# A change to a kernel

A Trainium2 kernel in Tile. Each change is traced through the code before it is run; then its result is given, and at the end why.

## The inputs

From the reference program:

~~~python
kernel_name = 'mk_hybrid_d2_jaxref_r8_bc2f41'
~~~

The reference program's inputs, by name, type and shape:

~~~text
L0_attn_a_x: float32 [4, 512, 128]
L0_attn_a_Wq: float32 [128, 128]
L0_attn_a_Wk: float32 [128, 128]
L0_attn_a_Wv: float32 [128, 128]
L0_attn_a_Wo: float32 [128, 128]
L0_attn_b_Wq: float32 [128, 128]
L0_attn_b_Wk: float32 [128, 128]
L0_attn_b_Wv: float32 [128, 128]
L0_attn_b_Wo: float32 [128, 128]
L0_attn_b_bo: float32 [128]
L0_attn_b_proj: float32 [16, 32, 8]
L0_ffn_gate_w: float32 [8, 128]
L0_ffn_w1: float32 [8, 128, 128]
L0_ffn_b1: float32 [8, 128]
L0_ffn_w2: float32 [8, 128, 128]
L0_ffn_b2: float32 [8, 128]
L0_ffn_w3: float32 [8, 128, 128]
L0_ffn_b3: float32 [8, 128]
L0_ffn_sw1: float32 [256, 128]
L0_ffn_sw2: float32 [256, 128]
L0_ffn_sw3: float32 [128, 256]
L1_attn_a_Wq: float32 [128, 512]
L1_attn_a_Wk: float32 [128, 512]
L1_attn_a_Wv: float32 [128, 512]
L1_attn_a_Wa: float32 [128, 512]
L1_attn_a_ba: float32 [512]
L1_attn_a_Wo: float32 [512, 128]
L1_attn_a_gamma: float32 [128]
L1_attn_a_beta: float32 [128]
L1_attn_b_wq: float32 [128, 128]
L1_attn_b_wk: float32 [128, 128]
L1_attn_b_wv: float32 [128, 128]
L1_attn_b_wo: float32 [128, 128]
L1_attn_b_gn_w: float32 [128]
L1_attn_b_gn_b: float32 [128]
L1_ffn_w_gate: float32 [352, 128]
L1_ffn_w_up: float32 [352, 128]
L1_ffn_w_down: float32 [128, 352]
~~~

## The kernel

This version passes the check below. Parts that the changes do not touch are left out, as marked.

~~~python
import collections
from contextlib import ExitStack, contextmanager, nullcontext
from types import SimpleNamespace
import numpy as np
import concourse.bass as bass
import concourse.tile as tile
from concourse import mybir
F32 = mybir.dt.float32
BF16 = mybir.dt.np(mybir.dt.bfloat16)
U32 = mybir.dt.uint32
AF = mybir.ActivationFunctionType
ALU = mybir.AluOpType
AX = mybir.AxisListType
P = 128
B, T = 4, 512
NT = B * T // P
J = T // P
H, DH = 16, 8
NG, HG = 4, 4
M = 32
E = 8
NH, DI = 8, 64
FF, NF, BLK = 352, 3, 16
# ... lines 24 to 30 left out
    own = np.zeros((P, NG, HG, DH + 1), f)
# ... lines 32 to 34 left out
    c["first"] = np.tile(np.arange(E, 0, -1, dtype=f), (P, 1))
    c["two"] = (r[:, None] // DI == np.arange(2)[None, :]).astype(f)
    lev = np.zeros((P, 6, 64), f)
    for l in range(6):
        right = r[(r >> l) & 1 == 1]
# ... lines 40 to 71 left out
def _arrange(**a):
# ... lines 73 to 81 left out
    o["bo"] = np.tile(a["L0_attn_b_bo"], (P, 1))
# ... lines 83 to 94 left out
def _bc(ap, n):
    return ap.unsqueeze(len(ap.shape)).to_broadcast(list(ap.shape) + [n])
def _over(ap, n):
    return ap.unsqueeze(1).to_broadcast([ap.shape[0], n] + list(ap.shape[1:]))
class Net:
    def __init__(self, ctx, tc, d):
        self.tc, self.nc, self.d = tc, tc.nc, d
        nc = self.nc
        self.acts = ctx.enter_context(tc.tile_pool(name="acts", bufs=1))
        self.stat = ctx.enter_context(tc.tile_pool(name="stat", bufs=2))
        self.psum = None
        self.X = self.acts.tile([P, NT, P], F32, tag="X", name="X")
        self.n = 0
        xv = d["x"].rearrange("(n p) d -> p n d", p=P)
        for b in range(B):
            nc.sync.dma_start(self.X[:, b * J:(b + 1) * J, :], xv[:, b * J:(b + 1) * J, :])
        self.k = {}
        self.load(self.acts, ("ident",))
# ... lines 113 to 116 left out
        self.ident = self.k["ident"]
        self.quantized = None
    @contextmanager
    def banks(self, single, pairs):
        pool = lambda name, bufs: self.tc.tile_pool(name=name, bufs=bufs, space=bass.MemoryType.PSUM)
        with ExitStack() as ctx:
# ... lines 123 to 133 stand in the diff
    def bank(self, shape=(P, T), pool=None, dtype=F32):
        return (pool or self.psum).tile(list(shape), dtype, tag="bank", name=self.nm("bank"))
    def new(self, pool, shape, tag, **kw):
        return pool.tile(list(shape), F32, tag=tag, name=self.nm(tag), **kw)
    def xb(self, b):
        return self.X[:, b * J:(b + 1) * J, :]
    def rstd(self, var, tag, pool=None):
        nc = self.nc
        r = self.new(pool or self.stat, var.shape, tag)
        v, t = (self.new(self.stat, var.shape, tag + n) for n in "vt")
        ts, tt = nc.gpsimd.tensor_scalar, nc.gpsimd.tensor_tensor
        nc.vector.tensor_scalar(v, var, 1e-5, None, ALU.add)
        nc.vector.tensor_scalar(r.bitcast(U32), v.bitcast(U32), 1, None, ALU.logical_shift_right)
        nc.vector.tensor_scalar(r.bitcast(U32), r.bitcast(U32), -1, 0x5f3759df, ALU.mult, ALU.add)
        for _ in range(3):
# ... lines 149 to 158 left out
    def centred(self, pool, b, mv, r, tag="xn"):
        xn = self.new(pool, [P, J, P], tag)
# ... lines 161 to 163 left out
    def normed(self, pool, b, tag="xn"):
        mv = self.new(self.stat, [P, J, 2], "mvb")
        self.moments(b, mv)
        return self.centred(pool, b, mv, self.rstd(mv[:, :, 1], "rstdb"), tag)
    def norm(self, src):
        nc = self.nc
        mv = self.new(self.stat, [P, NT, 2], "mv")
        for i in range(NT):
            st = self.new(self.stat, [P, 6], "bn", bufs=4)
            nc.vector.bn_stats(st, src(i))
            nc.vector.bn_aggr(mv[:, i, :], st)
        r = self.rstd(mv[:, :, 1], "rstd")
        def make(pool, b, tag):
            xn = self.new(pool, [P, J, P], tag)
            for j in range(J):
                i = b * J + j
                nc.vector.tensor_scalar(xn[:, j, :], src(i), mv[:, i, 0:1], r[:, i:i + 1], ALU.subtract, ALU.mult)
            return xn
        return make
    def transposed(self, pool, xn, tag, scale=None, bias=None, banks=None):
        nc = self.nc
        out = self.new(pool, [P, T], tag)
        ps = self.bank(pool=banks)
        for j in range(J):
            nc.tensor.transpose(ps[:, j * P:(j + 1) * P], xn[:, j, :], self.ident)
        if scale is None:
            nc.scalar.copy(out, ps)
        else:
            nc.scalar.activation(out, ps, AF.Identity, scale=scale, bias=bias)
        return out
    def xi(self, i):
        return self.X[:, i, :]
    def mm(self, out, lhsT, rhs, start=True, stop=True):
# ... lines 197 to 203 stand in the diff
        scale = float(np.float32(1.0) / np.sqrt(np.float32(DH)))
        by_query = (((0, 0), (1, P)), ((2, 0),), ((3, 0),))
        by_key = (((0, 0),), ((1, 0), (3, 3 * P)), ((2, 0),))
        ALL = range(HG)
        with ExitStack() as ctx:
            tp = lambda name, bufs: ctx.enter_context(self.tc.tile_pool(name="a_" + name, bufs=bufs))
            big, mid, pt = tp("big", 1), tp("mid", 2), tp("pt", 3)
            pair = lambda: self.pairs.tile([P, 2, T], F32, tag="pair", name=self.nm("pair"))
            norm = self.norm(self.xi)
            tops, qs, ks, vs = [], [], [], []
            for i in range(2):
                for of, shape, tag in ((tops, [P, J, P], "tops"), (qs, [P, NG, T], "qpad"), (ks, [P, NG, T], "kpad"),
                                       (vs, [P, J, H, 32], "vpad")):
                    t = self.new(big, shape, f"{tag}{i}")
# ... lines 218 to 221 left out
                    nc.vector.tensor_scalar(ks[i][:, G, :], ks[i][:, G, :], k["kone"], None, ALU.add)
            ots = {}
            def prepare(b):
                xs = self.transposed(mid, norm(mid, b, "xn"), "xnT")
# ... lines 226 to 237 left out
            def maxima(g, step):
                b, G = divmod(g, NG)
                q, kk, top = qs[b % 2], ks[b % 2], tops[g % 2]
# ... lines 241 to 262 left out
            def weigh(g, qm, step):
                b, G = divmod(g, NG)
                kk = ks[b % 2]
# ... lines 266 to 272 left out
                ws = []
# ... lines 274 to 289 left out
            def project(b):
                ot = ots.pop(b)
                mg = self.new(mid, [P, J, P], "mg")
                for half in range(2):
                    ps = pair()
                    for jj in range(2):
                        j = 2 * half + jj
                        for G in range(NG):
                            nc.tensor.transpose(ps[:, jj, G * P:(G + 1) * P], ot[:, G, j * P:(j + 1) * P], self.ident)
                    num = ps.rearrange("p j (h r) -> p j h r", r=32)
                    den = self.new(mid, [P, 2, H], "den")
                    nc.vector.tensor_scalar(den, num[:, :, :, DH], 1e-12, None, ALU.max)
                    nc.vector.reciprocal(den, den)
                    nc.vector.tensor_tensor(mg[:, 2 * half:2 * half + 2, :].rearrange("p j (h d) -> p j h d", d=DH),
                                            num[:, :, :, :DH], _bc(den, DH), ALU.mult)
                mT = self.transposed(mid, mg, "mT")
                ps = self.bank()
                for j in range(J):
                    self.mm(ps[:, j * P:(j + 1) * P], mT[:, j * P:(j + 1) * P], wo)
                self.add_x(b, ps)
            last = B * NG
            prepare(0)
            qm = None
            with self.tc.manual_schedule(engines={mybir.EngineType.PE}):
                for g in range(last + 1):
                    po, ws = None, None
                    for s in range(len(by_query)):
                        if g < last:
                            maxima(g, by_query[s])
                        if g:
                            now = weigh(g - 1, qm, by_key[s])
                            if ws is None:
                                po = self.bank()
                            else:
                                values(g - 1, po, ws, by_key[s - 1])
                            ws = now
                        if s == 0 and g > 1 and (g - 1) % NG == 0:
# ... lines 327 to 332 stand in the diff
                        nc.scalar.copy(ots[b][:, G, :], po)
# ... lines 334 to 357 stand in the diff
            tt(none, ps, b2, ALU.add)
            stt(none, none, -1.0, b3, ALU.mult, ALU.mult)
            ps = bank([E, P])
# ... lines 361 to 369 stand in the diff
                self.mm(ps[:, j, :], xnT[q][:, chunks[j]], gate)
# ... lines 371 to 383 stand in the diff
                tt(out, x, _bc(m, E), ALU.is_equal)
                tt(out, out, first, ALU.mult)
                red(m, out, ALU.max)
                tt(out, out, _bc(m, E), ALU.is_equal)
            pick(c, s)
            stt(t, c, -2.0, s, ALU.mult, ALU.add)
            pick(u, t)
            tt(c, c, u, ALU.add)
            tt(s, s, c, ALU.mult)
            w = part[q] = rt.tile([P, J, 3, E], mybir.dt.bfloat16, tag="part", name=self.nm("part"))
            nc.vector.tensor_copy(w[:, :, 0, :], s)
            tt(s, s, w[:, :, 0, :], ALU.subtract)
            nc.vector.tensor_copy(w[:, :, 1, :], s)
            tt(s, s, w[:, :, 1, :], ALU.subtract)
            nc.vector.tensor_copy(w[:, :, 2, :], s)
            nc.vector.tensor_scalar(c, c, -1.0, 1.0, ALU.mult, ALU.add)
            chosen[q] = c
        def by_expert(q):
# ... lines 402 to 416 stand in the diff
            nc.scalar.activation(h, p, AF.Tanh, scale=0.5, bias=hb)
            nc.gpsimd.tensor_scalar(h, h, 0.5, 0.5, ALU.mult, ALU.add)
            stt(h, p, b, h, ALU.add, ALU.mult)
# ... lines 420 to 426 stand in the diff
            tt(shares[q][:, c, :], silu(p1, 0.0, 0.0, through_tanh), p2, ALU.mult)
# ... lines 428 to 434 stand in the diff
            c = slice(e * P, (e + 1) * P)
# ... lines 436 to 442 stand in the diff
        def second(q, e, h, x3):
# ... lines 444 to 452 stand in the diff
        def total(q):
            py = bank()
            for c in range(2):
                for j in range(J):
                    self.mm(py[:, chunks[j]], shares[q][:, c, chunks[j]], sw3[:, chunks[c]], start=(c == j == 0), stop=False)
            for j in range(J):
                self.mm(py[:, chunks[j]], away[q][:, chunks[j]], c8, start=False, stop=False)
            for j in range(J):
                self.mm(py[:, chunks[j]], sums[q][:, chunks[j]], self.ident, start=False, stop=(j == J - 1))
            self.add_x(q % B, py)
# ... lines 463 to 468 stand in the diff
        A = DH + 1
        W = HG * A
        scale, eps = 1.0 / float(np.sqrt(DH)), 1e-6
        tp = lambda name, bufs: ctx.enter_context(self.tc.tile_pool(name="f_" + name, bufs=bufs))
        one, two, sm = tp("one", 1), tp("two", 2), tp("sm", 3)
        chunks = [slice(c * P, (c + 1) * P) for c in range(J)]
        tt, stt = nc.vector.tensor_tensor, nc.vector.scalar_tensor_tensor
        bank = lambda shape=(P, T): self.bank(shape, banks)
        def project(xs, w, tag):
            ps = bank()
            self.mm(ps, w, xs)
            z = self.new(one, [P, T], "z" + tag)
            nc.scalar.activation(z, ps, AF.Copy, scale=scale)
            ps = bank()
            for j in range(J):
                self.mm(ps[:, chunks[j]], xs[:, chunks[j]], w)
            zz, n = self.new(one, [P, J * H, DH], "zz"), self.new(two, [P, J * H], "n" + tag)
            nc.scalar.activation(zz.rearrange("p h d -> p (h d)"), ps, AF.Square, scale=scale)
            nc.vector.tensor_reduce(n, zz, AX.X, ALU.add)
            return z, n
        def feature(z, n, j, phi):
            ps = bank()
            self.mm(ps, z[:, chunks[j]], pb)
            xw = ps.rearrange("p (h m) -> p h m", m=M)
            top = self.new(sm, [P, H], "top")
            nc.vector.tensor_reduce(top, xw, AX.X, ALU.max)
            stt(top, n[:, j * H:(j + 1) * H], 0.5, top, ALU.mult, ALU.add)
# ... lines 496 to 509 stand in the diff
            for j in range(J):
# ... lines 511 to 532 stand in the diff
                    self.mm(ps[:, G * W:(G + 1) * W], fk[:, j, G * P:(G + 1) * P],
                            va[:, j, G * HG:(G + 1) * HG, :].rearrange("p h a -> p (h a)"),
                            start=(j == 0), stop=(j == J - 1))
            kv = self.new(one, [P, NG * W], "kv")
            tt(kv, ps, k["own"], ALU.mult)
            ft = {}
            def turn(j):
                ps = bank()
                for G in range(NG):
                    nc.tensor.transpose(ps[:, G * P:(G + 1) * P], fq[:, j, G * P:(G + 1) * P], self.ident)
                ft[j] = self.new(two, [P, T], "ft")
                nc.scalar.copy(ft[j], ps)
            mg = self.new(one, [P, J, P], "mg")
# ... lines 546 to 556 left out
            yield
            divide(0)
            divide(1)
            turn(2)
            turn(3)
            yield
            divide(2)
            divide(3)
            yield
            mT = self.transposed(one, mg, "mT", banks=banks)
            yield
            ps = bank()
            for j in range(J):
# ... lines 570 to 590 stand in the diff
            run = run.rearrange("p c t -> p (c t)")
            same = self.new(big, [P, P], "same")
            nc.gpsimd.memset(same, 0.0)
            for r in rows:
                nc.gpsimd.memset(same[r, r], 1.0)
            edge = self.new(big, [P, B, 2, NG, J], "edge")
            rn = self.new(big, [P, B, J, NG, 2], "rn")
            xs, D, KD = {}, {}, {}
            def gates(b, mid, banks=None):
                self.moments(b, mv[:, b])
                r = self.rstd(mv[:, b, :, 1], "rstdb")
                nc.gpsimd.tensor_copy(r1[:, b], r)
                v = self.new(self.stat, [P, J], "v2")
                nc.gpsimd.tensor_tensor(v, mv[:, b, :, 1], r, ALU.mult)
                nc.gpsimd.tensor_tensor(v, v, r, ALU.mult)
# ... lines 606 to 612 stand in the diff
                for p in range(NG):
                    ps = self.bank(pool=banks)
                    self.mm(ps, wa[:, p * P:(p + 1) * P], xs[b])
                    nc.scalar.activation(D[b][:, p, :], ps, AF.Exp, scale=-1.0, bias=nba[:, p:p + 1])
                    if p == 1:
                        yield
                nc.vector.tensor_scalar(D[b], D[b], 1e18, None, ALU.min)
                nc.scalar.activation(D[b], D[b], AF.Ln, bias=1.0)
                at = lambda t, i: t.rearrange("p g (c t) -> p g c t", t=P)[:, :, :, i]
                for p in range(NG):
                    nc.vector.tensor_tensor_scan(D[b][:, p, :], run, D[b][:, p, :], 0.0, ALU.mult, ALU.add)
                for h in range(2):
                    two = slice(2 * h, 2 * h + 2)
                    nc.gpsimd.tensor_copy(edge[:, b, 0, two], at(D[b][:, two, :], P // 2 - 1))
                    for p in (2 * h, 2 * h + 1):
                        c = D[b][:, p, :].rearrange("p (c t) -> p c t", t=P)
# ... lines 629 to 643 stand in the diff
            def norms(b, p, kk):
                for j in range(J):
# ... lines 646 to 732 stand in the diff
                tt(V[:, j, :].rearrange("p (h d) -> p h d", d=DI), ps.rearrange("p (h d) -> p h d", d=DI),
                   _bc(rn[:, b, j].rearrange("p q x -> p (q x)"), DI), ALU.mult)
            def project(b, pool, ot):
                res = self.centred(pool, b, mv[:, b], r1[:, b], "res")
                nc.gpsimd.tensor_tensor(self.xb(b), self.xb(b), res, ALU.add)
                ps = self.bank()
                for j in range(J):
                    for p in range(NG):
# ... lines 741 to 747 stand in the diff
                    self.chunked(arm, tp, D, KD, edge, same, tri, wq, xs, by_token, project)
            with choice.Else():
                with ExitStack() as arm, self.banks(8, 0):
                    self.closed(arm, tp, wq, wk, wa, xs, by_token, project)
    def chunked(self, arm, tp, D, KD, edge, same, tri, wq, xs, by_token, project):
        nc = self.nc
        tt = nc.vector.tensor_tensor
        rows = [slice(0, DI), slice(DI, P)]
        chunks = [slice(c * P, (c + 1) * P) for c in range(J)]
        once, two = tp(arm, "once", 1), tp(arm, "two", 2)
        ws = [self.new(once, [P, 2, T], f"w{i}") for i in range(3)]
        for w in ws:
            nc.gpsimd.memset(w, 0.0)
        done = 0
        def prepare(b, st):
# ... lines 763 to 774 left out
            def keys(p):
                ps = self.bank([P, J - 1, P])
                for c in range(J - 1):
                    nc.tensor.transpose(ps[:, c, :], KD[b][:, p, chunks[c]], self.ident)
                nc.scalar.copy(st["K"][:, p], ps)
# ... lines 780 to 817 left out
        with self.tc.manual_schedule(engines={mybir.EngineType.PE}):
# ... lines 819 to 821 left out
            for b in range(B):
                ot = self.new(once, [P, NG, T], "ot")
                after = {}
                todo = prepare(b + 1, after) if b + 1 < B else []
# ... lines 826 to 836 left out
    def closed(self, arm, tp, wq, wk, wa, xs, by_token, project):
        nc, k = self.nc, self.k
        gs = k["gs"]
        lev = k["lev"].bitcast(U32)
        rows = [slice(0, DI), slice(DI, P)]
        sm = tp(arm, "closed", 1)
# ... lines 843 to 845 left out
        def attend(b, p, V, ot):
# ... lines 847 to 856 left out
            pd = self.bank([P, J, 2])
# ... lines 858 to 918 left out
            nc.scalar.copy(ot[:, p, :], po)
        for b in range(B):
            ot, V = self.new(sm, [P, NG, T], "ot"), self.new(sm, [P, J, T], "V")
            for j in range(J):
                by_token(sm, b, j, V)
            for p in range(NG):
# ... lines 925 to 980 stand in the diff
        with ExitStack() as ctx:
            tp = lambda name, bufs: ctx.enter_context(self.tc.tile_pool(name="q_" + name, bufs=bufs))
            mid, qp, hp = tp("mid", 2), tp("qp", 2), tp("hp", 1)
            norm = self.norm(self.xi)
            last = FF - 2 * P
            def first(b):
                xq = self.new(mid, [P, T], "xq")
                self.fp4(qp, xq, norm(mid, b, "xn").rearrange("p j d -> p (j d)"))
                ps = self.bank()
                for j in range(J):
                    nc.tensor.transpose(ps[:, j * P:(j + 1) * P], xq[:, j * P:(j + 1) * P], self.ident)
                xT = self.new(mid, [P, T], "xT")
                nc.scalar.copy(xT, ps)
                h = self.new(mid, [P, J * FF], "h")
                for j in range(J):
                    pg, pu = self.bank(), self.bank()
                    self.mm(pg[:, :FF], xT[:, j * P:(j + 1) * P], wT[:, :FF])
                    self.mm(pu[:, :FF], xT[:, j * P:(j + 1) * P], wT[:, FF:])
                    o = h[:, j * FF:(j + 1) * FF]
                    nc.scalar.activation(o, pg[:, :FF], AF.Silu)
                    nc.vector.tensor_tensor(o, o, pu[:, :FF], ALU.mult)
                hq = self.new(mid, [P, J * FF], "hq")
                self.fp4(hp, hq, h)
                return hq
# ... lines 1005 to 1019 left out
            ahead = None
            for b in range(B):
                now = first(b)
                if ahead is not None:
                    second(b - 1, ahead)
                ahead = now
            second(B - 1, ahead)
    def retention(self):
        nc, k = self.nc, self.k
        wr = k["wr"]
        wq, wk = wr[:, :P], wr[:, P:2 * P]
        o = 2 * P
        wqp, wkp, wvp, wo = (wr[:, o + i * T:o + (i + 1) * T] for i in range(4))
        gw, gb = (wr[:, o + 4 * T + i * NG:o + 4 * T + (i + 1) * NG] for i in range(2))
        dec = k["dec"].rearrange("p (h t) -> p h t", t=P)
        with ExitStack() as ctx:
            tp = lambda name, bufs: ctx.enter_context(self.tc.tile_pool(name="r_" + name, bufs=bufs))
            mid, qk, sm = tp("mid", 2), tp("qk", 3), tp("sm", 2)
            norm = self.norm(self.xi)
            xnT = {}
# ... lines 1040 to 1065 left out
            def weigh(b, G):
                xs = xnT[b]
# ... lines 1068 to 1072 left out
                ws = []
# ... lines 1074 to 1122 left out
            for b in range(B):
                st = states(b)
                y = self.new(mid, [P, NG, T], "y")
                ahead = None
                for G in range(NG):
                    ws = weigh(b, G)
                    if ahead is not None:
                        values(G - 1, ahead, *st, y)
                    ahead = ws
                    if G == 1 and done is not None:
                        finish(*done)
                values(NG - 1, ahead, *st, y)
                done = (b, y)
            finish(*done)
    def store(self, out):
        ov = out.rearrange("(n p) d -> p n d", p=P)
# ... lines 1139 to 1151 stand in the diff
        for i, (stages, names) in enumerate(layers):
            with tc.tile_pool(name=f"layer{i}", bufs=1, reuse_waits="tile") as pool:
                net.load(pool, names)
                for s in stages:
                    banks = BANKS.get(s, (8, 0))
                    with net.banks(*banks) if banks else nullcontext():
                        getattr(net, s)()
        net.store(out)
def kernel(**inputs):
    import concourse.bacc as bacc
    from concourse.bass_utils import run_bass_kernel_spmd
# ... lines 1163 to 1172 left out
~~~

## The check

Each version is built for the chip and then run in the instruction-level simulator with its race detector on. The run must end, and the outputs must be finite and agree with the reference within bounds. A version can fail by a data race, a semaphore race, a deadlock, NaN or inf, wrong values, a read of memory that it has not written, or a refusal by the build. The simulator fills memory that was never written with NaN and refuses most reads of bytes that still belong to an earlier tile. Tile gives a tile its slot at its first write; tiles of one tag take their slots in the order in which the code first writes them, while other ready work may be reordered; a deadlock over slots is found when the kernel is built.

## Change 1, to the kernel above

~~~diff
--- before.py
+++ after.py
@@ -123,11 +123,16 @@
             self.psum = ctx.enter_context(pool("psum", single))
             self.pairs = ctx.enter_context(pool("pairs", pairs)) if pairs else None
             yield
-    def load(self, pool, names):
+    def room(self, pool, names):
         for name in names:
             src = self.d[name]
             self.k[name] = pool.tile(list(src.shape), src.dtype, tag=name, name=self.nm(name))
-            self.nc.sync.dma_start(self.k[name], src)
+    def fetch(self, names):
+        for name in names:
+            self.nc.sync.dma_start(self.k[name], self.d[name])
+    def load(self, pool, names):
+        self.room(pool, names)
+        self.fetch(names)
     def nm(self, s):
         self.n += 1
         return f"{s}_{self.n}"
@@ -197,7 +202,7 @@
         self.nc.tensor.matmul(out, lhsT=lhsT, rhs=rhs, start=start, stop=stop)
     def add_x(self, b, ps):
         self.nc.vector.tensor_tensor(self.xb(b), self.xb(b), ps.rearrange("p (j d) -> p j d", d=P), ALU.add)
-    def attention(self):
+    def attention(self, beside=None):
         nc, k = self.nc, self.k
         wa = k["wa"]
         wq, wk, wv, wo = (wa[:, i * P:(i + 1) * P] for i in range(4))
@@ -327,6 +332,8 @@
                             project((g - 1) // NG - 1)
                         if s == 1 and g % NG == 1 and g // NG + 1 < B:
                             prepare(g // NG + 1)
+                        if beside:
+                            beside(3 * g + s)
                     if g:
                         b, G = divmod(g - 1, NG)
                         values(g - 1, po, ws, by_key[-1])
@@ -334,24 +341,31 @@
                     if g < last:
                         qm = shifted(g)
                 project(B - 1)
-    def experts(self, ctx, banks):
+    def experts(self, ctx):
         nc, k = self.nc, self.k
         we, ws = k["we"], k["ws"]
         w1, w3, w2 = (we[:, i * E * P:(i + 1) * E * P] for i in range(3))
         sw1, sw2, sw3 = (ws[:, i * 2 * P:(i + 1) * 2 * P] for i in range(3))
         gate, b1, b2, b3 = (ws[:, 6 * P + i * E:6 * P + (i + 1) * E] for i in range(4))
         tp = lambda name, bufs: ctx.enter_context(self.tc.tile_pool(name="e_" + name, bufs=bufs))
-        big, mid, sm, rt = tp("big", 1), tp("mid", 2), tp("sm", 3), tp("rt", 2)
+        big, pre, rt = tp("big", 1), tp("pre", 2), tp("rt", 2)
+        more, banks = {}, [None]
+        def enlarge(ctx, psum):
+            for name, bufs in (("mid", 2), ("sm", 3)):
+                more[name] = ctx.enter_context(self.tc.tile_pool(name="e_" + name, bufs=bufs))
+            banks[0] = psum
         chunks = [slice(c * P, (c + 1) * P) for c in range(J)]
         tt, stt = nc.vector.tensor_tensor, nc.vector.scalar_tensor_tensor
-        bank = lambda shape=(P, T), dtype=F32: self.bank(shape, banks, dtype)
+        bank = lambda shape=(P, T), dtype=F32: self.bank(shape, banks[0], dtype)
         half = self.new(big, [P, E], "half")
         nc.vector.tensor_scalar(half, b1, 0.5, None, ALU.mult)
         c8 = self.new(big, [E, P], "c8")
         xn, xnT, wT, away, shares, sums, part, chosen = ({} for _ in range(8))
         def of_none():
             none = self.new(big, [P, E], "none")
-            nc.scalar.activation(none, b1, AF.Silu)
+            nc.scalar.activation(none, half, AF.Tanh)
+            nc.vector.tensor_scalar(none, none, 0.5, 0.5, ALU.mult, ALU.add)
+            tt(none, none, b1, ALU.mult)
             ps = bank([P, E])
             for e in range(E):
                 self.mm(ps[:, e:e + 1], w2[:, e * P:(e + 1) * P], none[:, e:e + 1])
@@ -361,9 +375,9 @@
             nc.tensor.transpose(ps, none, self.ident)
             nc.scalar.copy(c8, ps)
         def norm(q):
-            xn[q] = self.normed(mid, q % B)
+            xn[q] = self.normed(pre, q % B)
         def turn(q):
-            xnT[q] = self.transposed(mid, xn.pop(q), "xnT", banks=banks)
+            xnT[q] = self.transposed(pre, xn.pop(q), "xnT", banks=banks[0])
         def route(q):
             ps = bank([P, J, E])
             for j in range(J):
@@ -371,13 +385,13 @@
             full = [P, J, E]
             red = lambda out, x, op: nc.vector.tensor_reduce(out, x, AX.X, op)
             s, t, u, c = (self.new(rt, full, n) for n in ("sc", "rt", "ru", "chosen"))
-            m = self.new(rt, [P, J], "rm")
+            m, d = self.new(rt, [P, J], "rm"), self.new(rt, [P, J], "rd")
             red(m, ps, ALU.max)
             tt(s, ps, _bc(m, E), ALU.subtract)
             nc.scalar.activation(s, s, AF.Exp)
-            red(m, s, ALU.add)
-            nc.vector.reciprocal(m, m)
-            tt(s, s, _bc(m, E), ALU.mult)
+            red(d, s, ALU.add)
+            nc.vector.reciprocal(d, d)
+            tt(s, s, _bc(d, E), ALU.mult)
             first = _over(k["first"], J)
             def pick(out, x):
                 red(m, x, ALU.max)
@@ -402,15 +416,15 @@
             ps = bank([3 * E, T], mybir.dt.bfloat16)
             for j in range(J):
                 nc.tensor.transpose(ps[:, chunks[j]], part[q][:, j].rearrange("p k e -> p (k e)"), k["identb"])
-            wT[q] = mid.tile([3 * E, T], mybir.dt.bfloat16, tag="wT", name=self.nm("wT"))
+            wT[q] = pre.tile([3 * E, T], mybir.dt.bfloat16, tag="wT", name=self.nm("wT"))
             nc.scalar.copy(wT[q], ps)
             ps = bank([E, T])
             for j in range(J):
                 nc.tensor.transpose(ps[:, chunks[j]], chosen[q][:, j, :], self.ident)
-            away[q] = self.new(mid, [E, T], "away")
+            away[q] = self.new(pre, [E, T], "away")
             nc.scalar.copy(away[q], ps)
         def silu(p, b, hb, through_tanh):
-            h = self.new(sm, [P, T], "h")
+            h = self.new(more["sm"], [P, T], "h")
             if not through_tanh:
                 nc.scalar.activation(h, p, AF.Silu, bias=b)
                 return h
@@ -420,7 +434,7 @@
             return h
         def shared(q, c, through_tanh):
             if c == 0:
-                shares[q] = self.new(mid, [P, 2, T], "share")
+                shares[q] = self.new(more["mid"], [P, 2, T], "share")
             p1, p2 = bank(), bank()
             self.mm(p1, sw1[:, chunks[c]], xnT[q])
             self.mm(p2, sw2[:, chunks[c]], xnT[q])
@@ -428,7 +442,7 @@
         def scaled(q, e):
             ps = bank()
             self.mm(ps, k["sel"][:, e * P:(e + 1) * P], wT[q])
-            xe = self.new(sm, [P, T], "xe")
+            xe = self.new(more["sm"], [P, T], "xe")
             tt(xe, xnT[q], ps, ALU.mult)
             return xe
         def first(q, e, xe, through_tanh):
@@ -436,7 +450,7 @@
             ph, p3 = bank(), bank()
             self.mm(ph, w1[:, c], xe)
             self.mm(p3, w3[:, c], xe)
-            x3 = self.new(sm, [P, T], "x3")
+            x3 = self.new(more["sm"], [P, T], "x3")
             h = silu(ph, b1[:, e:e + 1], half[:, e:e + 1], through_tanh)
             nc.scalar.activation(x3, p3, AF.Identity, bias=b3[:, e:e + 1])
             return h, x3
@@ -444,9 +458,9 @@
             ps = bank()
             self.mm(ps, w2[:, e * P:(e + 1) * P], h)
             if e == 0:
-                y = sums[q] = self.new(mid, [P, T], "sum")
+                y = sums[q] = self.new(more["mid"], [P, T], "sum")
             else:
-                y = self.new(sm, [P, T], "y")
+                y = self.new(more["sm"], [P, T], "y")
             stt(y, ps, b2[:, e:e + 1], x3, ALU.add, ALU.mult)
             if e:
                 nc.gpsimd.tensor_tensor(sums[q], sums[q], y, ALU.add)
@@ -463,6 +477,7 @@
         return SimpleNamespace(**locals())
     def favor(self, ctx, banks):
         nc, k = self.nc, self.k
+        self.load(ctx.enter_context(self.tc.tile_pool(name="f_w", bufs=1)), ("wb", "own", "bo"))
         wb = k["wb"]
         wq, wk, wv, wo = (wb[:, i * P:(i + 1) * P] for i in range(4))
         pb = wb[:, 4 * P:]
@@ -496,14 +511,26 @@
             arg = self.new(sm, [P, T], "arg")
             tt(arg.rearrange("p (h m) -> p h m", m=M), xw, _bc(top, M), ALU.subtract)
             nc.scalar.activation(arg, arg, AF.Exp)
-            nc.gpsimd.tensor_scalar(phi[:, j, :], arg, eps, None, ALU.add)
+            nc.gpsimd.tensor_scalar(phi[:, j, :], arg, 1.0, eps, ALU.mult, ALU.add)
         def pieces(b):
             xn = self.normed(two, b)
             yield
+            yield
+            yield
             xs = self.transposed(two, xn, "xnT", banks=banks)
             nc.gpsimd.tensor_tensor(self.xb(b), self.xb(b), _over(k["bo"], J), ALU.add)
             yield
             zk, nk = project(xs, wk, "k")
+            yield
+            zq, nq = project(xs, wq, "q")
+            fk, fq = self.new(one, [P, J, T], "fk"), self.new(one, [P, J, T], "fq")
+            yield
+            feature(zk, nk, 0, fk)
+            feature(zk, nk, 1, fk)
+            yield
+            feature(zk, nk, 2, fk)
+            feature(zk, nk, 3, fk)
+            yield
             va = self.new(one, [P, J, H, A], "va")
             nc.gpsimd.memset(va[:, :, :, DH:A], 1.0)
             ps = bank()
@@ -511,22 +538,12 @@
                 self.mm(ps[:, chunks[j]], xs[:, chunks[j]], wv)
             for j in range(J):
                 nc.scalar.copy(va[:, j, :, :DH], ps[:, chunks[j]].rearrange("p (h d) -> p h d", d=DH))
-            yield
-            fk, fq = self.new(one, [P, J, T], "fk"), self.new(one, [P, J, T], "fq")
-            feature(zk, nk, 0, fk)
-            feature(zk, nk, 1, fk)
-            yield
-            zq, nq = project(xs, wq, "q")
-            yield
-            feature(zk, nk, 2, fk)
-            feature(zk, nk, 3, fk)
-            yield
             feature(zq, nq, 0, fq)
+            yield
             feature(zq, nq, 1, fq)
-            yield
             feature(zq, nq, 2, fq)
+            yield
             feature(zq, nq, 3, fq)
-            yield
             ps = bank([P, NG * W])
             for G in range(NG):
                 for j in range(J):
@@ -570,21 +587,47 @@
                 self.mm(ps[:, chunks[j]], mT[:, chunks[j]], wo)
             self.add_x(b, ps)
         return pieces
-    def middle(self):
+    def front(self):
         nc, k = self.nc, self.k
-        wg, gs = k["wg"], k["gs"]
-        wq, wk, wv, wa, wo = (wg[:, i * T:(i + 1) * T] for i in range(5))
-        tri = k["tri"].bitcast(U32)
         tt = nc.vector.tensor_tensor
         rows = [slice(0, DI), slice(DI, P)]
         chunks = [slice(c * P, (c + 1) * P) for c in range(J)]
-        tp = lambda c, name, bufs: c.enter_context(self.tc.tile_pool(name="g_" + name, bufs=bufs))
-        with ExitStack() as ctx:
-            big = tp(ctx, "big", 1)
+        tp = lambda c, name, bufs, **kw: c.enter_context(self.tc.tile_pool(name="g_" + name, bufs=bufs, **kw))
+        manual = lambda: self.tc.manual_schedule(engines={mybir.EngineType.PE})
+        with ExitStack() as ctx, ExitStack() as now:
+            rooms = ("identb", "ws", "first", "we", "sel")
+            self.room(tp(now, "w", 1), rooms)
+            ex = self.experts(now)
+            with ExitStack() as att:
+                self.load(tp(att, "wa", 1), ("wa", "kone", "lateb"))
+                right = tp(att, "qw", 1, side="right")
+                self.room(right, ("wf",))
+                self.fetch(rooms + ("wf",))
+                att.enter_context(self.banks(2, 3))
+                todo = collections.defaultdict(list)
+                quantize = self.quantized_weights(right)
+                todo[8].append(ex.of_none)
+                for q in range(3):
+                    for late, what in ((3, ex.norm), (7, ex.turn), (8, ex.route), (12, ex.by_expert)):
+                        if 15 + 12 * q + late < 51 and (q < 2 or what is ex.norm):
+                            todo[15 + 12 * q + late].append(lambda q=q, what=what: what(q))
+                def beside(step):
+                    for do in todo[step]:
+                        do()
+                    if step >= 4:
+                        next(quantize, None)
+                self.attention(beside)
+                for _ in quantize:
+                    pass
+            big = tp(ctx, "big", 1, side="right")
+            names = ("gs", "wg", "two", "tri", "lev")
+            self.room(big, names)
+            gs, wg = k["gs"], k["wg"]
+            wq, wk, wv, wa, wo = (wg[:, i * T:(i + 1) * T] for i in range(5))
+            tri = k["tri"].bitcast(U32)
             mv = self.new(big, [P, B, J, 2], "gmvx")
             r1, r2 = self.new(big, [P, B, J], "r1"), self.new(big, [P, B, J], "r2")
             nba = self.new(big, [P, NG], "nba")
-            nc.vector.tensor_scalar(nba, gs[:, :NG], -1.0, None, ALU.mult)
             run = self.new(big, [P, J, P], "run")
             nc.gpsimd.memset(run, 1.0)
             nc.gpsimd.memset(run[:, :, 0:1], 0.0)
@@ -606,7 +649,8 @@
                 r = self.rstd(v, "rstdb")
                 nc.gpsimd.tensor_tensor(r2[:, b], r1[:, b], r, ALU.mult)
                 xn = self.centred(mid, b, mv[:, b], r2[:, b])
-                yield
+                for _ in range(4):
+                    yield
                 xs[b] = self.transposed(big, xn, f"xs{b}", scale=gs[:, NG:NG + 1], bias=gs[:, NG + 1:NG + 2], banks=banks)
                 yield
                 D[b] = self.new(big, [P, NG, T], f"D{b}")
@@ -629,15 +673,15 @@
                         nc.gpsimd.tensor_tensor(c, c, _bc(edge[:, b, 0, p], P), ALU.subtract)
                 nc.gpsimd.tensor_copy(edge[:, b, 1], at(D[b], P - 1))
             pds = {}
-            def keys(b, p):
+            def keys(b, p, gp):
                 if p == 0:
-                    KD[b] = self.new(keep, [P, NG, T], f"KD{b}")
-                    pds[b] = self.bank([P, J, NG, 2])
+                    KD[b] = self.new(gp.keep, [P, NG, T], f"KD{b}")
+                    pds[b] = self.bank([P, J, NG, 2], gp.pd)
                 if p % 2 == 0:
                     nc.scalar.activation(KD[b][:, p:p + 2, :], D[b][:, p:p + 2, :], AF.Exp)
-                ps = self.bank()
+                ps = self.bank(pool=gp.side)
                 self.mm(ps, wk[:, p * P:(p + 1) * P], xs[b])
-                kk = self.new(mid, [P, T], "kk", bufs=4)
+                kk = self.new(gp.mid, [P, T], "kk")
                 nc.scalar.activation(kk, ps, AF.Square)
                 tt(KD[b][:, p, :], ps, KD[b][:, p, :], ALU.mult)
                 return kk
@@ -646,87 +690,86 @@
                     self.mm(pds[b][:, j, p, :], kk[:, chunks[j]], k["two"])
                 if p == NG - 1:
                     nc.vector.tensor_scalar(rn[:, b], pds[b], 1e-24, None, ALU.max)
-            def judge():
+            def judge(banks):
                 ok = self.new(big, [P, B * 2 * NG * J], "ok")
                 nc.vector.tensor_scalar(ok, edge.rearrange("p b e g c -> p (b e g c)"), 30.0, None, ALU.is_le)
                 one = self.new(big, [P, 1], "one")
                 nc.vector.tensor_reduce(one, ok, AX.X, ALU.min)
-                ps = self.bank([1, 1])
+                ps = self.bank([1, 1], banks)
                 self.mm(ps, one, self.onesp)
                 flag = big.tile([1, 1], mybir.dt.int32, tag="flag", name=self.nm("flag"))
                 nc.vector.tensor_scalar(flag, ps, P - 0.5, None, ALU.is_ge)
                 return flag
-            manual = lambda: self.tc.manual_schedule(engines={mybir.EngineType.PE})
-            with ExitStack() as now:
-                psum = lambda name, bufs: now.enter_context(self.tc.tile_pool(name=name, bufs=bufs, space=bass.MemoryType.PSUM))
-                own, side = psum("own", 5), psum("side", 3)
-                ex = self.experts(now, own)
-                behind = now.enter_context(ExitStack())
+            with ExitStack() as run_:
+                psum = lambda c, name, bufs: c.enter_context(self.tc.tile_pool(name=name, bufs=bufs, space=bass.MemoryType.PSUM))
+                ex.enlarge(run_, psum(run_, "own", 5))
+                behind = run_.enter_context(ExitStack())
+                side = psum(behind, "side", 3)
                 fv = self.favor(behind, side)
-                now.enter_context(manual())
+                self.fetch(names)
+                nc.vector.tensor_scalar(nba, gs[:, :NG], -1.0, None, ALU.mult)
+                run_.enter_context(manual())
                 at = collections.defaultdict(list)
                 for q in range(2 * B):
                     n = E * q
-                    at[n - 7].append(lambda q=q: ex.norm(q))
-                    at[n - 6].append(lambda q=q: ex.turn(q))
-                    at[n - 5].append(lambda q=q: ex.route(q))
-                    at[n - 3].append(lambda q=q: ex.by_expert(q))
+                    if q >= 2:
+                        at[max(n - 12, 0)] += [lambda q=q: ex.norm(q)] if q > 2 else []
+                        at[max(n - 9, 3 if q == 2 else 7)].append(lambda q=q: ex.turn(q))
+                        at[max(n - 8, 4 if q == 2 else 8)].append(lambda q=q: ex.route(q))
+                        at[n - 3].append(lambda q=q: ex.by_expert(q))
                     at[n - 2].append(lambda q=q: ex.shared(q, 0, q > 1))
                     at[n - 1].append(lambda q=q: ex.shared(q, 1, q > 1))
                     at[n + E + 2].append(lambda q=q: ex.total(q))
                 active = []
                 for b in range(B):
-                    at[E * b + 12].append(lambda b=b: active.append(fv(b)))
-                quantize = self.quantized_weights(now, side)
-                def weights():
+                    at[E * b + 11].append(lambda b=b: active.append(fv(b)))
+                late, gp = [], SimpleNamespace()
+                def gate_pools():
                     behind.close()
-                    active.append(quantize)
-                at[E * (B + 2)].append(weights)
-                gmid = []
-                def gate(b):
-                    if not gmid:
-                        gmid.append(tp(now, "mid", 2))
-                    active.append(gates(b, gmid[0], side))
+                    gp.side, gp.pd = psum(run_, "side2", 2), psum(run_, "pd", 1)
+                    gp.mid = tp(run_, "mid", 2)
+                    gp.keep = tp(ctx, "keep", 1, side="right")
+                at[E * (B + 1) + 3].append(gate_pools)
+                def one_key(b, p):
+                    late.append((b, p, keys(b, p, gp)))
+                    if len(late) > 1:
+                        norms(*late.pop(0))
                 for b in range(B - 1):
-                    at[E * (B + b) + (16 if b == 0 else 12)].append(lambda b=b: gate(b))
+                    n = E * (B + b) + 11
+                    at[n].append(lambda b=b: active.append(gates(b, gp.mid, gp.side)))
+                    for p in range(NG):
+                        at[min(n + 9 + p, 2 * B * E + 2)].append(lambda b=b, p=p: one_key(b, p))
                 expert = [(q, e) for q in range(2 * B) for e in range(E)]
                 xe, ahead = [], None
-                for n in range(-7, 2 * B * E + 4):
+                def move():
+                    active[:] = [g for g in active if next(g, self) is None]
+                for n in range(-2, 2 * B * E + 3):
                     for start in at[n]:
                         start()
-                    if n == -3:
-                        ex.of_none()
+                    move()
                     if 0 <= n + 2 < len(expert):
                         xe.append(ex.scaled(*expert[n + 2]))
-                    now_ = None
+                    new = None
                     if 0 <= n < len(expert):
-                        now_ = (*expert[n], *ex.first(*expert[n], xe.pop(0), n >= 12))
+                        new = (*expert[n], *ex.first(*expert[n], xe.pop(0), n >= 12))
+                    move()
                     if ahead is not None:
                         ex.second(*ahead)
-                    ahead = now_
-                    active[:] = [g for g in active if next(g, self) is None]
+                    ahead = new
+                last = gates(B - 1, gp.mid, gp.side)
+                for _ in last:
+                    move()
                 for g in active:
                     for _ in g:
                         pass
-            keep = tp(ctx, "keep", 1)
-            before = ctx.enter_context(ExitStack())
-            mid = tp(before, "kmid", 2)
-            with self.banks(8, 0), manual():
-                late = []
-                last = gates(B - 1, mid)
-                for b in range(B):
-                    for p in range(NG):
-                        late.append((b, p, keys(b, p)))
-                        if len(late) > 2:
-                            norms(*late.pop(0))
-                        if b < 2 and p % 2:
-                            next(last, None)
-                    if b == 2:
-                        flag = judge()
+                flag = judge(gp.side)
+                for p in range(NG):
+                    one_key(B - 1, p)
                 while late:
                     norms(*late.pop(0))
                 nc.scalar.activation(rn, rn, AF.Sqrt)
                 nc.vector.reciprocal(rn, rn)
+            now.close()
             def by_token(pool, b, j, V):
                 ps = self.bank()
                 self.mm(ps, xs[b][:, chunks[j]], wv)
@@ -741,7 +784,6 @@
                         self.mm(ps[:, chunks[j]], ot[:, p, chunks[j]], wo[:, p * P:(p + 1) * P],
                                 start=(p == 0), stop=(p == NG - 1))
                 self.add_x(b, ps)
-            before.close()
             fine = nc.values_load(flag, min_val=0, max_val=1)
             with self.tc.If(fine > 0) as choice:
                 with ExitStack() as arm, self.banks(4, 2):
@@ -925,56 +967,61 @@
                 attend(b, p, V, ot)
             project(b, sm, ot)
     def fp4(self, pool, dst, src):
+        for _ in self.fp4_pieces(pool, dst, src):
+            pass
+    def fp4_pieces(self, pool, dst, src, pin=lambda ins: ins):
         nc = self.nc
         n = src.shape[1]
         nb = n // BLK
         blk = lambda t: t.rearrange("p (n k) -> p n k", k=BLK)
-        ts, stt = nc.vector.tensor_scalar, nc.vector.scalar_tensor_tensor
+        ts = lambda *a: pin(nc.vector.tensor_scalar(*a))
+        stt = lambda *a: pin(nc.vector.scalar_tensor_tensor(*a))
         sc, rc = self.new(pool, [P, nb], f"sc{n}"), self.new(pool, [P, nb], f"rc{n}")
-        nc.vector.tensor_reduce(sc, blk(src), AX.X, ALU.max, apply_absolute_value=True)
+        pin(nc.vector.tensor_reduce(sc, blk(src), AX.X, ALU.max, apply_absolute_value=True))
+        yield
         ts(sc, sc, 1.0 / 6.0, 1e-12, ALU.mult, ALU.max)
-        nc.vector.reciprocal(rc, sc)
+        pin(nc.vector.reciprocal(rc, sc))
         ts(sc, sc, 0.5, None, ALU.mult)
+        yield
         z, a, s, u = (self.new(pool, [P, n], f"{t}{n}") for t in "zasu")
         nc.gpsimd.tensor_tensor(blk(z), blk(src), _bc(rc, BLK), ALU.mult)
         nc.scalar.activation(a, z, AF.Abs)
+        yield
         ts(s, a, 0.25, None, ALU.is_gt)
+        yield
         ts(u, a, 5.0, 2.0, ALU.is_gt, ALU.mult)
-        stt(s, a, 0.75, s, ALU.is_gt, ALU.add)
-        stt(u, a, 3.5, u, ALU.is_gt, ALU.add)
-        stt(s, a, 1.25, s, ALU.is_gt, ALU.add)
-        stt(u, a, 2.5, u, ALU.is_gt, ALU.add)
-        stt(s, a, 1.75, s, ALU.is_gt, ALU.add)
+        yield
+        for t, middle in ((s, 0.75), (u, 3.5), (s, 1.25), (u, 2.5), (s, 1.75)):
+            stt(t, a, middle, t, ALU.is_gt, ALU.add)
+            yield
         stt(s, u, 2.0, s, ALU.mult, ALU.add)
+        yield
         stt(s.bitcast(U32), z.bitcast(U32), 0x80000000, s.bitcast(U32), ALU.bitwise_and, ALU.bitwise_or)
         nc.gpsimd.tensor_tensor(blk(dst), blk(s), _bc(sc, BLK), ALU.mult)
-    def quantized_weights(self, ctx, banks):
+        yield
+    def quantized_weights(self, pool):
         nc = self.nc
         wT = self.acts.tile([P, 2 * FF], F32, tag="fwT", name="fwT")
         dT = self.acts.tile([P, NF * P], F32, tag="fdT", name="fdT")
         self.quantized = wT, dT
-        def pieces():
-            pool = ctx.enter_context(self.tc.tile_pool(name="qw", bufs=1))
-            wf = self.k["wf"]
-            n = 2 * NF * P
-            q = self.new(pool, [P, n + FF], "qw")
-            self.fp4(pool, q[:, :n], wf[:, :n])
-            self.fp4(pool, q[:, n:], wf[:, n:])
-            for _ in range(8):
-                yield
-            for g in range(2):
-                ps = self.bank(pool=banks)
-                for c in range(NF):
-                    nc.tensor.transpose(ps[:, c * P:(c + 1) * P], q[:, (g * NF + c) * P:(g * NF + c + 1) * P], self.ident)
+        wf = self.k["wf"]
+        n = NF * P
+        for g in range(3):
+            w = n if g < 2 else FF
+            q = self.new(pool, [P, w], f"qw{w}")
+            yield from self.fp4_pieces(pool, q, wf[:, g * n:g * n + w], self.tc.keep_in_program_order)
+            yield
+            yield
+            ps = self.bank()
+            for c in range(NF):
+                w = P if g < 2 else min(P, FF - c * P)
+                nc.tensor.transpose(ps[:w, c * P:(c + 1) * P], q[:, c * P:c * P + w], self.ident)
+            if g < 2:
                 nc.scalar.copy(wT[:, g * FF:(g + 1) * FF], ps[:, :FF])
-            ps = self.bank(pool=banks)
-            for c in range(NF):
-                w = min(P, FF - c * P)
-                nc.tensor.transpose(ps[:w, c * P:(c + 1) * P], q[:, n + c * P:n + c * P + w], self.ident)
-            nc.scalar.copy(dT[:, :2 * P], ps[:, :2 * P])
-            w = FF - 2 * P
-            nc.scalar.copy(dT[:w, 2 * P:], ps[:w, 2 * P:3 * P])
-        return pieces()
+            else:
+                nc.scalar.copy(dT[:, :2 * P], ps[:, :2 * P])
+                nc.scalar.copy(dT[:w, 2 * P:], ps[:w, 2 * P:3 * P])
+            yield
     def fp4_ffn(self):
         nc = self.nc
         wT, dT = self.quantized
@@ -1139,13 +1186,11 @@
         for b in range(B):
             self.nc.sync.dma_start(ov[:, b * J:(b + 1) * J, :], self.xb(b))
 LAYERS = (
-    (("attention", "middle"),
-     ("wa", "kone", "identb", "lateb", "ws", "first", "we", "sel", "wb", "own", "bo", "wf",
-      "gs", "wg", "two", "tri", "lev")),
+    (("front",), ()),
     (("fp4_ffn", "retention", "fp4_ffn"), ("wr", "qdec", "kdec", "same", "cdec", "dec", "avg")),
 )
-SPAN = {"middle": 4}
-BANKS = {"attention": (2, 3), "middle": None}
+SPAN = {"front": 5}
+BANKS = {"front": None}
 def program(tc, d, out, layers=LAYERS):
     with ExitStack() as ctx:
         net = Net(ctx, tc, d)
~~~

### Trace

1. Hunks in order.
- `load` splits into `room` (a tile per name, no write) and `fetch` (the DMAs).
- `attention` gains `beside`, called with `3 * g + s`.
- `experts` loses `banks`. Pools become big, pre, rt, and `enlarge` adds mid, sm and the PSUM pool later. `of_none` computes silu through Tanh, and `route` gains tag "rd".
- xn, xnT, wT and away move to `pre`; h, xe, x3, y, share and sum go to `more[...]`.
- `favor` loads wb, own and bo itself, adds `ALU.mult` by 1.0 before eps, and shifts yields.
- `middle` becomes `front`: room, experts, attention pools, fetch, attention, then the right-side `big`, a new step table, PSUM 5+3 then 5+2+1, and keys moved into the loop.
- `fp4` becomes a generator, and `quantized_weights` runs in three groups with tags of width 384 and 352.
- The layer table calls `front` with no names.

2. Split of `load`. `room` binds `self.k[name] = pool.tile(...)` and emits no instruction. The only writer is `self.nc.sync.dma_start(self.k[name], self.d[name])` in `fetch`. Every user of a roomed name therefore has to come after its `fetch` in the code. The names roomed separately are identb, ws, first, we, sel; wf; and gs, wg, two, tri, lev.

3. First group, in the order executed by `front`:
`self.room(tp(now, "w", 1), rooms)`
`ex = self.experts(now)`
then the pool "wa" is loaded, `self.room(right, ("wf",))`, and `self.fetch(rooms + ("wf",))`.
Does `experts` emit anything while it is being constructed? Its body has `gate, b1, b2, b3 = (ws[:, 6 * P + i * E: ...])` with `ws = k["ws"]`, and then, outside any inner function, `nc.vector.tensor_scalar(half, b1, 0.5, None, ALU.mult)`. That is a VectorE read of columns 776 to 783 of the ws tile. At that point no instruction has written the tile. The dma_start for ws is traced afterwards.

4. Can dependency tracking repair this? Dependencies follow traced access order. The read of ws has no earlier writer, and the later DMA is a write after that read, so it is ordered behind it or at best not before it. The tile receives its slot at its first write, and here the read precedes that write. The read therefore meets a tile never written. If it were given bytes, they would be NaN fill, and `half` would feed `nc.scalar.activation(none, half, AF.Tanh)` and the Tanh bias. Before the change, the single layer-level `net.load(pool, names)` issued the ws DMA before any stage, which protected this line; that load now gets `()`.

5. Second group: gs, wg and others are roomed in `front`, and `nba` was moved to just after `self.fetch(names)`. The `gs[:, NG:...]` slices are used only in `gates`, run from n=43. `memset` of run and same reads nothing. This group is in order. wf: `next(quantize, None)` first runs at step 4, after the fetch. wb, own and bo are loaded at the top of `favor`.

6. Attention steps: g 0..16, s 0..2, so steps 0..50. q=0: norm 18, turn 22, route 23, by_expert 27. q=1: 30, 34, 35, 39. q=2: norm only, at 42. `project(b)` runs at g=5, 9, 13, which is steps 15, 27, 39, each before the norm of that batch. Batch 3 is projected at the end, and its norm is at n=12. PSUM is 2 + 3*2 = 8 banks.

7. Expert loop. q=2 turns at 7, routes at 8, goes by_expert at 13, and its first `scaled` is at n=14. q=3: 12, 15, 16, 21, with `scaled` at 22. Do X updates precede q=4's norm at 20? total(0) is at 10 and favor(0) starts at 11 with two `move()` per n, giving 18 moves before 20. The printed yields number 14 plus any in the left-out lines 546-556, so the end comes on move 15 or a little later; this holds for up to three hidden yields.

8. Gates: favor(3) starts at 35 and has 16 moves before `gate_pools` at 43, enough for the printed 15; hidden yields could consume the slack and are not visible. PSUM after that is 5+2+1 = 8. gates(0) is appended at 43 after `gate_pools`, since that entry was appended to `at[43]` first. Keys for b=2 are all at 66. gates(2), started at 59, has had 14 moves against about 6 or 7 printed yields. The loop's last n is 66, so total(7) at 66 runs.

9. `pds` uses one bank: the first write of batch b+1 comes in `norms` after batch b's last norms, because `late` is FIFO. `judge` follows the completion of `last`, so all four edges are written.

10. fp4 split: groups read wf 0:384, 384:768, 768:1120, widths divisible by 16 (24, 24, 22 blocks). The last `w` in group 2 is 96, as `dT[:w, 2*P:]` needs. The threshold sequence is unchanged. `keep_in_program_order` is not printed and nothing is concluded from it. In `route`, splitting m and d keeps the values. `of_none` equals b1*(0.5*tanh(b1/2)+0.5), which is silu.

11. Weighing: everything after step 4 closes on the printed lines or has slack only in hidden ones. The read of ws in `experts` is certain on every schedule and comes before any expert work. The forecast is a read of a tile that nothing has written, reported at the `half` instruction. A lesser possibility is that the same fault surfaces as a build refusal or a slot deadlock, since the slot would come only from the later DMA.

Verdict before the run: it reads memory that it has not written, or goes out of bounds (chance of passing: 4 in 100).

### Result

The version read memory that it had not written, or went out of bounds.

~~~text
RuntimeError: Attempt to read data for sbuf tensor ws_3_79 (id: 11) accessed memory that's uninitialized
~~~

## Trying a fix

Step 3 found it: the unwritten tensor `ws_3_79` is the tile roomed for `ws`, read by the `half` instruction as `experts` is constructed, ahead of `fetch`. The repair must put that read after the DMA; `of_none`, first user of `half`, keeps the fetch order.

~~~diff
--- before.py
+++ after.py
@@ -359,9 +359,9 @@
         bank = lambda shape=(P, T), dtype=F32: self.bank(shape, banks[0], dtype)
         half = self.new(big, [P, E], "half")
-        nc.vector.tensor_scalar(half, b1, 0.5, None, ALU.mult)
         c8 = self.new(big, [E, P], "c8")
         xn, xnT, wT, away, shares, sums, part, chosen = ({} for _ in range(8))
         def of_none():
             none = self.new(big, [P, E], "none")
+            nc.vector.tensor_scalar(half, b1, 0.5, None, ALU.mult)
             nc.scalar.activation(none, half, AF.Tanh)
             nc.vector.tensor_scalar(none, none, 0.5, 0.5, ALU.mult, ALU.add)
~~~

`of_none` runs once, at step 8 of attention, after `fetch` has issued the `ws` DMA, so the read of `b1` depends on that write. `half` is written there before its own Tanh and before every `silu` of the expert loop. No tile, byte or PSUM bank is added. The remaining risk is a second fault in the moved expert or gate steps that the early stop hid, since left-out lines conceal some yields. Chance of passing: 85 in 100.

The patched version passed the check.

The pass confirms that the read of `ws` was the fault and that the fault is cured; the patched version was not run on a chip. The read now follows the DMA with no order added beyond that, and nothing of the change is given up. Fetching `ws` between `room` and `self.experts(now)` should also mend it (not run), but would place that DMA ahead of the load of `wa` in the code. The try says that left-out lines conceal some yields; the printed lines show only that they may.

## Why change 1 failed

The rule that decides the case is that the bytes that a VectorE instruction reads must be written before it reads them. It comes from the stated check; the order of the two accesses comes from the code. Before the change, `net.load(pool, names)` issued the DMA before any stage ran, which protected the line.

A chip would be harmed too (not run): the multiply would use whatever bytes the slot holds, and `half` feeds `c8` and the Tanh biases.

The trace in hindsight. The forecast was right. Step 3 decided it by asking what `experts` emits while it is being constructed, and step 4 drew the consequence; the deciding claims of both hold. Step 1 says that `fp4` becomes a generator, which is false: `fp4` is still a plain function that runs the new generator `fp4_pieces` to its end. Step 5 calls the `gs` slices "used only in `gates`", but `closed` also binds `gs = k["gs"]` and its uses are left out, so that word is unproved; `closed` is called after the fetch, so the order still holds. Step 7 rests partly on left-out lines: 14 printed yields against 18 moves. Step 8 has the same kind of slack, 16 moves. The repair touches none of the step table, PSUM pools or quantization, so the pass of the patched version settles the doubts of steps 7 and 8 for the simulator only. The uninitialized read rules out the build refusal and slot deadlock that step 11 kept as lesser possibilities.

To carry over. When a load is split into reserving tiles and fetching them later, list every instruction emitted between the two, including those in the body of a constructor-like function that mostly defines closures, and check that none reads bytes of a reserved tile that no earlier instruction has written.
